# A change to a kernel

A Trainium2 kernel in raw Bass. Each change is traced through the code before it is run; then its result is given, and at the end why.

## The inputs

The reference program's inputs, by name, type and shape:

~~~text
x: float32 [6250, 160]
src: int32 [100000]
dst: int32 [100000]
edge_attr_10: float32 [100000, 10]
edge_attr_12: float32 [100000, 12]
edge_attr_3: float32 [100000, 3]
edge_attr_4: float32 [100000, 4]
edge_attr_64: float32 [100000, 64]
edge_attr_8: float32 [100000, 8]
node_vec1: float32 [6250, 1]
node_vec1_n2: float32 [6250, 1]
node_vec1_n3: float32 [6250, 1]
L0_gnn_W_sc0: float32 [64, 64]
L0_gnn_W_sc1: float32 [32, 32]
L0_gnn_W_l1_0: float32 [64, 64]
L0_gnn_W_l1_1: float32 [32, 32]
L0_gnn_W_fc1: float32 [12, 100]
L0_gnn_W_fc2: float32 [100, 192]
L0_gnn_W_l2_0: float32 [96, 64]
L0_gnn_W_l2_1: float32 [96, 32]
L1_gnn_Ws_sc_a: float32 [64, 64]
L1_gnn_Wv_sc_a: float32 [32, 32]
L1_gnn_Ws_sc_c: float32 [64, 64]
L1_gnn_Wv_sc_c: float32 [32, 32]
L1_gnn_Ws_l1_a: float32 [64, 64]
L1_gnn_Wv_l1_a: float32 [32, 32]
L1_gnn_Ws_l1_c: float32 [64, 64]
L1_gnn_Wv_l1_c: float32 [32, 32]
L1_gnn_W_fc1: float32 [10, 100]
L1_gnn_W_fc2: float32 [100, 192]
L1_gnn_Ws_l2_a: float32 [96, 96]
L1_gnn_Wv_l2_a: float32 [96, 96]
L1_gnn_Ws_l2_c: float32 [96, 96]
L1_gnn_Wv_l2_c: float32 [96, 96]
L1_gnn_Ws_l3: float32 [96, 64]
L1_gnn_Wv_l3: float32 [96, 32]
L2_gnn_W_skip0: float32 [64, 96]
L2_gnn_W_skip1: float32 [32, 32]
L2_gnn_W_nl0: float32 [64, 64]
L2_gnn_W_nl1: float32 [32, 32]
L2_gnn_W_fc1: float32 [64, 64]
L2_gnn_W_fc2: float32 [64, 224]
L2_gnn_W_out_s: float32 [96, 96]
L2_gnn_W_out_v: float32 [128, 32]
L3_gnn_sc_w0: float32 [64, 64]
L3_gnn_sc_w1: float32 [32, 32]
L3_gnn_lin1_w0: float32 [64, 64]
L3_gnn_lin1_w1: float32 [32, 32]
L3_gnn_fc_w1: float32 [8, 64]
L3_gnn_fc_w2: float32 [64, 192]
L3_gnn_lin2_w0: float32 [96, 64]
L3_gnn_lin2_w1: float32 [96, 32]
L3_gnn_lin3_w: float32 [96, 1]
~~~

## The kernel

This version passes the check below. Parts that the changes do not touch are left out, as marked.

~~~python
from contextlib import ExitStack
import numpy as np
import concourse.bass as bass
from concourse import mybir
F32 = mybir.dt.float32
I32 = mybir.dt.int32
BF16 = mybir.dt.bfloat16
U16 = mybir.dt.uint16
ALU = mybir.AluOpType
ACT = mybir.ActivationFunctionType
N = 6250
E = 100000
D = 160
BN = 123
NB = 51
NPAD = BN * NB
LAST = N - (NB - 1) * BN
EC = 782
EPAD = 128 * EC
NOKEY = NPAD - 1
G = 4
GE = 128 * G
NG = 252
ROWS = EPAD + GE
RA, RB = 36, 72
CHA, CHB = 34, 16
NCHA = EC // CHA
SB0, SB1 = 102, 140
NT0 = 25
SLOOP = NT0 * 8
NMIN, NMAX = (NT0 + 1, 50), (31, NG // 4 - 1)
assert SB0 + 2 * SLOOP + 2 * SB1 == EC and EC % CHA == 0
BLK, LAG = 4, 10
NEV, SKB = 5, 8
EARLY = 36
LASTB = [(0, 7), (7, 17), (17, 29), (29, 42), (42, NB)]
OUT_SP, OUT_ACT = [(0, 7), (7, 17), (17, 29), (35, 42), (47, NB - 1)], [(29, 35), (42, 47)]
ND, KT = 13, 3
NBK = -(-NB // BLK)
def chunks(c0, n):
    return [(c, min(CHB, c0 + n - c)) for c in range(c0, c0 + n, CHB)]
BCH = [chunks(0, SB0), chunks(SB0 + SLOOP, SB1), chunks(SB0 + 2 * SLOOP + SB1, SB1)]
BL0 = [SB0, SB0 + SLOOP + SB1]
MAGIC = 12582912.0
C_S, C_X = float(np.sin(np.pi / 8)), float(np.cos(np.pi / 8))
R3 = float(np.sqrt(3.0))
LAYERS = [
# ... lines 48 to 52 left out
YC, SRCC, LOCC = 30, 34, 35
SHC, DSTC, LOCB, POSC = 64, 69, 70, 71
_INS = [
# ... lines 56 to 64 left out
def program(nc, A, out):
    ctx = ExitStack()
    with ctx:
        def sb(name, shape, dt=F32):
            return ctx.enter_context(nc.sbuf_tensor(name, shape, dt))
        def sem(name):
            return ctx.enter_context(nc.semaphore(name))
        TA = nc.dram_tensor("TA", (ROWS, RA), F32).ap()
        TB = nc.dram_tensor("TB", (ROWS, RB), F32).ap()
        PB = nc.dram_tensor("PB", (EPAD, RB - 64), F32).ap()
        HT = nc.dram_tensor("HT", (NPAD, D), F32).ap()
        SC = nc.dram_tensor("SC", (NPAD, 192), F32).ap()
        X = sb("X", [BN, NB, D])
        ACC = sb("ACC", [128, NB * 4 * BN])
        WK = sb("WK", [128, 11736])
        NP = WK[:, 8704:11736]
        PS = ctx.enter_context(nc.psum_tensor("PS", [128, 4096], F32))
# ... lines 82 to 85 left out
        SA, SCC = sb("SA", [BN, NB]), sb("SCC", [BN, NB])
        STT = sb("STT", [BN, NB, 6])
        MV = sb("MV", [BN, NB, 2])
        VE, RS, NM = sb("VE", [BN, NB]), sb("RS", [BN, NB]), sb("NM", [BN, NB])
        ANG, KK, SNC = sb("ANG", [BN, NB]), sb("KK", [BN, 2, NB]), sb("SNC", [BN, 2, NB])
        TI = [sb("TIA", [64, 256], I32), sb("TIB", [64, 256], I32)]
        BKO = [sb("BKOA", [128, 256]), sb("BKOB", [128, 256])]
        NIF = sb("NIF", [1, 1])
        NI = [sb("NIA", [1, 1], I32), sb("NIB", [1, 1], I32)]
        FLG = sb("FLG", [1, 1], I32)
        WS = [sb("WS0", [64, 128]), sb("WS1", [128, 128]), sb("WS2", [64, 160]), sb("WS3", [64, 128])]
        KV = [sb("KV0", [96, 192]), sb("KV1", [96, 2, 192]), sb("KV2", [96, 192]), sb("KV3", [96, 192])]
        F1 = [sb(f"F1_{l}", [128 if l == 2 else p["kf"], p["hid"]]) for l, p in enumerate(LAYERS)]
        FB = [sb(f"FB{l}", [112 if l == 3 else 6 * p["kf"], p["hid"]], BF16) if l != 2 else None
# ... lines 100 to 108 left out
        OS = [ACC[0:96, 24000 + o:24000 + o + n] for o, n in ((0, 64), (64, 128), (192, 96), (288, 64))]
        OV = [ACC[0:p, 24352 + o:24352 + o + n] for o, n, p in ((0, 32, 96), (32, 64, 96), (96, 32, 128), (128, 32, 96))]
        OS[1], OV[1] = (t.rearrange("p (a n) -> p a n", a=2) for t in (OS[1], OV[1]))
        WO = [sb(f"WO{l}", [p["ch"], p["nch"], (160, 320, 192, 161)[l]]) for l, p in enumerate(LAYERS)]
        L3W = sb("L3W", [96, 1])
        ZERO = sb("ZERO", [128, 1])
        RSC = sb("RSC", [128, 2])
        def wk(a, n, p=128):
            return WK[0:p, a:a + n]
# ... lines 118 to 123 left out
        PX = ACC[:, 0:EC * (RB - 64)].rearrange("p (c f) -> p c f", f=RB - 64)
# ... lines 125 to 130 left out
        LT, ONE = NP[:, 0:128], NP[:, 128:256]
        CNT, INC, OFF = (NP[:, 256 + i * NB:256 + (i + 1) * NB] for i in range(3))
        CF = NP[:, 410:411]
        GI, CMP, BASF = NP[:, 640:896], NP[0:NB, 896:1152], NP[:, 1152:1408]
        GRP, DD, DDB, NGF = NP[0:NB, 411:412], NP[0:NB, 412:413], NP[0:NB, 1408:1536], NP[0:1, 413:414]
        ICC = NP[0:NB, 414:415]
        at = 0
        def take(n, p=128):
            nonlocal at
            v = WK[0:p, at:at + n]
            at += n
            return v
        TT = [take(G * RB) for _ in range(4)]
        TS = [WK[:, u * G * RA:(u + 1) * G * RA] for u in range(8)]
        gb = [take(G * D) for _ in range(2)]
        ET = [take(GE // 2) for _ in range(2)]
        HR = take(3 * GE + 2 * G * 32)
        HH = [[HR[:, i * w:(i + 1) * w] for i in range(2)] for w in (GE, GE, GE // 2, GE // 2)]
        g3 = [HR[:, GE + i * G * D:GE + (i + 1) * G * D] for i in range(2)]
        ga = [ACC[:, NB * 3 * BN + i * G * D:NB * 3 * BN + (i + 1) * G * D] for i in range(2)]
        GB = [[t.rearrange("p (t f) -> p t f", t=G) for t in gb + (ga, ga, [], g3)[l]] for l in range(4)]
        OH = [take(G * BN).rearrange("p (t f) -> p t f", t=G) for _ in range(2)]
        MS = [take(G * 480) for _ in range(2)]
# ... lines 154 to 161 left out
        XS = [twf[:, i * 144:(i + 1) * 144].bitcast(BF16).rearrange("p (t f) -> p t f", t=G) for i in range(4)]
        XR = twf[:, 576:624].rearrange("p (t f) -> p t f", t=G)
        txf = tx.rearrange("p t c f -> p (t c f)")
        tuf = [HR[:, 3 * GE:3 * GE + 2 * G * 32], txf[:, 0:2 * G * 32]]
        TU = [[tuf[k][:, i * G * 32:(i + 1) * G * 32].rearrange("p (t f) -> p t f", t=G) for i in range(2)]
              for k in (0, 0, 0, 1)]
        tt1 = [HR[:, 2 * GE:2 * GE + G * 64], ACC[:, NB * 3 * BN + EARLY * D:NB * 3 * BN + EARLY * D + G * 64]]
        TW = [[t.rearrange("p (t f) -> p t f", t=G) for t in (tt0, x)] for x in (tt1[0], tt1[0], tt0, tt1[1])]
        SL = [tx.rearrange("p t c f -> p (t c f)")[:, u * RB:(u + 2) * RB] for u in range(4)]
# ... lines 171 to 176 left out
        EVL = [EV0, EV1, EV1, EV1]
        SK = [WK[0:BN, 4480 + i * SKB * 192:4480 + (i + 1) * SKB * 192].rearrange("p (j d) -> p j d", j=SKB) for i in range(2)]
        OUTB = WK[0:BN, 0:NB * 161].rearrange("p (j d) -> p j d", j=NB)
        SKE = ACC[0:BN, NB * 3 * BN:NB * 3 * BN + EARLY * D].rearrange("p (j d) -> p j d", j=EARLY)
        SKL = WK[0:BN, NB * 161:NB * 161 + (NB - EARLY) * D].rearrange("p (j d) -> p j d", j=NB - EARLY)
        OO = [WK[0:BN, 2432 + i * 192:2624 + i * 192] for i in range(2)]
        SG = [WK[0:BN, 2816 + i * 96:2912 + i * 96] for i in range(2)]
        FP = [WK[0:BN, 3008 + i * 160:3168 + i * 160] for i in range(2)]
        hz = [WK[0:BN, 3328 + i * 320:3648 + i * 320] for i in range(2)]
        RW = [NP[0:96, 1856 + i * 96:1952 + i * 96] for i in range(4)]
        RWT = [NP[0:96, 2368 + i * 96:2464 + i * 96] for i in range(4)]
        RW3s, RW3v = NP[0:96, 2880:2944], NP[0:96, 2944:2976]
        def bank(i, n=512, p=128):
            return PS[0:p, i * 512:i * 512 + n]
# ... lines 191 to 197 left out
        psA = [bank(6), bank(7)]
# ... lines 199 to 225 left out
            def __init__(self, l):
                self.L = [sem(f"e{l}_L{i}") for i in range(4)]
                self.G = [sem(f"e{l}_G{i}") for i in range(2 if l == 2 else 4)]
                self.H = [sem(f"e{l}_H{i}") for i in range(2)] if l == 2 else None
                self.T, self.E, self.F1, self.S, self.F2, self.M, self.A, self.V, self.D, self.N = (
                    sem(f"e{l}_{n}") for n in ("T", "E", "F1", "S", "F2", "M", "A", "V", "D", "N"))
        EG = [Edge(l) for l in range(4)]
        block = ctx.enter_context(nc.Block())
        NKEYS = 2
        loads = []
        def kron(l, a, col, W):
            t = KV[l][:, a, :] if l == 1 else KV[l][:, :]
            for c in range(3):
                loads.append((t[32 * c:32 * c + 32, col + 32 * c:col + 32 * c + 32], W))
# ... lines 240 to 281 left out
        def ended(lo, t):
            j = t - 1 if lo == 2 else t
            return j // BLK if 0 <= j < NB and (j % BLK == BLK - 1 or j == NB - 1) else None
# ... lines 285 to 291 left out
        def htile(l, j):
            return slice(j * BN, (j + 1) * BN)
        def stored(ln, j):
            k = j % NEV
            return 16 * sum((2 if x >= 2 else 1) * sum(1 for y in range(j if x == ln else NB) if y % NEV == k)
                            for x in range(ln + 1))
        def all_stored(ln):
            return [16 * sum((2 if x >= 2 else 1) * sum(1 for y in range(NB) if y % NEV == k) for x in range(ln + 1))
                    for k in range(NEV)]
        def store(eng, ln, j):
            ev, sm = EVL[ln][j % NEV], s_hd[j % NEV]
            eng.wait_ge(s_ev, ln * NB + j + 1)
            eng.dma_start(HT[htile(ln, j), :], ev[:, 0:160]).then_inc(sm, 16)
            if ln >= 2:
                k = 192 if ln == 2 else 160
                eng.dma_start(SC[htile(ln, j), 0:k], ev[:, 160:160 + k]).then_inc(sm, 16)
        def put(eng, j0, j1):
            eng.wait_ge(s_xo, NB * 3 + j1)
            eng.dma_start(out[j0 * BN:j1 * BN, :].rearrange("(j p) d -> p j d", p=BN), X[:, j0:j1, :]).then_inc(s_out, 16)
        @block.sync
        def _(eng):
# ... lines 313 to 324 left out
            for T, R in ((TA, RA), (TB, RB)):
                eng.dma_start(T[EPAD:ROWS, :].rearrange("(p t) f -> p (t f)", p=128), zero[:, 0:G * R]).then_inc(s_zf, 16)
            eng.wait_ge(s_zf, 32)
            k = 0
# ... lines 329 to 334 left out
            eng.wait_ge(s_tb, 1)
            eng.dma_start(PB.rearrange("(p c) f -> p (c f)", p=128), ACC[:, 0:EC * (RB - 64)]).then_inc(s_px, 16)
            eng.wait_ge(s_px, 16)
            ev = A["eb"].rearrange("(p c) f -> p c f", p=128)
            pv = PB.rearrange("(p c) f -> p c f", p=128)
            def rows_b(t, c, m, sm):
                st = t[:, 0:m * RB].rearrange("p (c f) -> p c f", f=RB)
                eng.dma_start(st[:, :, 0:64], ev[:, c:c + m, :] if isinstance(c, int) else ev[:, bass.ds(c, m), :])\
                   .then_inc(sm, 16)
                eng.dma_start(st[:, :, 64:RB], pv[:, c:c + m, :] if isinstance(c, int) else pv[:, bass.ds(c, m), :])\
                   .then_inc(sm, 16)
            for c, m in BCH[0]:
# ... lines 347 to 353 left out
            for l, p in enumerate(LAYERS):
                e, b = EG[l], 0 if p["t"] == "A" else 1
                R, T = (RA, TA) if b == 0 else (RB, TB)
                eng.wait_ge(s_tab, 1 if b == 0 else 2)
# ... lines 358 to 362 left out
                eng.wait_ge(s_bk, NKEYS)
                n = eng.value_load(NI[b][0:1, 0:1], min_val=NMIN[b], max_val=NMAX[b])
                U = 4 if l == 2 else 8
                def load(i, u):
                    if l == 2:
                        eng.wait_ge(e.M, i * 4 + (u + 1))
                        eng.wait_ge(e.N, i * 4 + (u + 1))
                    else:
                        k = i * 8 if i is n else i * 8 + (u - 3)
                        eng.wait_ge(e.M, 4 if isinstance(i, int) else k)
                        eng.wait_ge(e.N, 4 if isinstance(i, int) else k)
                    r = eng.value_load(TI[b][32:33, bass.ds(i * U + (u + 1), 1)], min_val=0, max_val=EPAD)
                    eng.dma_start(TT[u][:, 0:G * R] if l == 2 else TS[u],
                                  T[bass.ds(r, GE), :].rearrange("(p t) f -> p (t f)", t=G)).then_inc(e.L[u if l == 2 else u // 2], 16)
                if l < 2:
                    def slot(i, u):
                        if not isinstance(i, int) or l or u >= 4:
                            eng.wait_ge(s_bs[u % 4], i * 32 + (u // 4 * 16 + 32 * NT0 * l))
                            eng.sem_inc(s_sep, 1)
                        rows_b(SL[u % 4], i * 8 + (BL0[l] + u), 1, s_bl[u % 4])
                    for u in range(8):
# ... lines 384 to 393 left out
                if l == 3:
# ... lines 395 to 399 left out
                    with eng.Fori(0, EARLY // 2) as i:
                        for u in range(8):
                            load(i + 1, u)
                            if u % 4 == 3:
                                eng.dma_start(SKE[:, bass.ds(i * 2 + u // 4, 1), :],
                                              SC[bass.ds(i * (2 * BN) + u // 4 * BN, BN), 0:160]
                                              .rearrange("(j p) d -> p j d", j=1)).then_inc(s_ske, 16)
                with eng.Fori((NT0, NT0, 0, EARLY // 2 + 1)[l], n) as i:
# ... lines 408 to 421 left out
                    def skip_rows(q):
                        m = min(SKB, NB - q * SKB)
                        eng.dma_start(SK[q % 2][:, 0:m, :],
                                      SC[q * SKB * BN:(q * SKB + m) * BN, 0:192].rearrange("(j p) d -> p j d", p=BN))\
                           .then_inc(s_sk[q % 2], 16)
# ... lines 427 to 435 left out
                if l == 3:
                    eng.sem_inc(s_tl, 1)
                    eng.wait_ge(s_le, 4)
            for j0, j1 in OUT_SP:
# ... lines 440 to 444 left out
        def _(eng):
# ... lines 446 to 457 left out
            eng.affine_select(out=ident[:, :], in_=ident[:, :], compare_op=ALU.not_equal, fill=1.0, base=0,
                              pattern=[[-1, 128]], channel_multiplier=1).then_inc(s_gm, 1)
            eng.affine_select(out=LT, in_=LT, compare_op=ALU.is_gt, fill=0.0, base=0,
                              pattern=[[1, 128]], channel_multiplier=-1).then_inc(s_gm, 1)
            eng.memset(zero, 0.0).then_inc(s_gm, 1)
            eng.memset(ONE, 1.0).then_inc(s_g, 1)
            for t in WO:
                eng.memset(t[:, :, :], 0.0).then_inc(s_wz, 1)
            eng.memset(ZERO[:, :], 0.0).then_inc(s_wz, 1)
            eng.iota(iota1[:, :], [[1, BN]], base=1, channel_multiplier=0,
                     allow_small_or_imprecise_dtypes=True).then_inc(s_g, 1)
            eng.iota(GI[:, :], [[1, 256]], base=-1, channel_multiplier=0,
                     allow_small_or_imprecise_dtypes=True).then_inc(s_gm, 1)
            k = 0
            def fill(st, sl):
                eng.tensor_copy(st[:, :, SRCC:SRCC + 1].bitcast(I32), keyB[:, sl].unsqueeze(2)).then_inc(s_prep, 1)
                eng.tensor_scalar(st[:, :, LOCC:LOCC + 1], keyA[:, sl].unsqueeze(2), 1.0, None, ALU.add).then_inc(s_prep, 1)
            def place(T, ps, st, sm):
                for q in range(st.shape[1]):
                    eng.indirect_dma_start(out=T[:, :], out_offset=bass.IndirectOffsetOnAxis(ap=ps(q), axis=0),
                                           in_=st[:, q, :], in_offset=None).then_inc(sm, 16)
            eng.wait_ge(s_key, 32)
            eng.wait_ge(s_fl, 1)
            flag = eng.value_load(FLG[0:1, 0:1], min_val=0, max_val=EPAD)
            TAv = TA[0:EPAD, :].rearrange("(p c) f -> p (c f)", p=128)
            for case in range(2):
                with eng.If_eq(flag.val, 0) if case == 0 else eng.If_ne(flag.val, 0):
                    if case == 1:
                        eng.wait_ge(s_pos, 1)
                    for k in range(NCHA):
# ... lines 488 to 496 left out
                        if k >= 1:
                            eng.wait_ge(s_ra[(k - 1) % 2], 16 * ((k - 1) // 2 + 1) * (1 if case == 0 else CHA))
                            eng.sem_inc(s_free, 1)
                    k = NCHA - 1
                    eng.wait_ge(s_ra[k % 2], 16 * (k // 2 + 1) * (1 if case == 0 else CHA))
                    eng.sem_inc(s_free, 1)
            eng.wait_ge(s_zf, 32)
            eng.sem_inc(s_tab, 1)
# ... lines 505 to 522 left out
            for l, p in enumerate(LAYERS):
                e, b = EG[l], 0 if p["t"] == "A" else 1
                R, vc = (RA, SRCC) if b == 0 else (RB, DSTC)
                if l == 0:
                    eng.wait_ge(s_bk, NKEYS)
                    eng.wait_ge(s_px, 16)
                    eng.memset(ACC[:, 0:NB * p["nch"] * BN], 0.0).then_inc(s_az, 1)
                elif l <= 2:
                    move(BCH[l], stageM)
# ... lines 532 to 540 left out
                def follow(i, u):
                    eng.wait_ge(e.A, i * 8 + (u + 1))
                    eng.sem_inc(s_sep, 1)
                def gather(i, u, first=False):
                    idx = TS[u].rearrange("p (t f) -> p t f", t=G)
                    eng.wait_ge(e.L[u // 2], i * 32 + 32)
                    eng.wait_ge(e.M, i * 8 + (u + 1))
                    eng.sem_inc(s_sep, 1)
                    if first:
                        follow(i, u)
                    for t in range(G):
                        eng.indirect_dma_start(
                            out=GB[l][u % 4][:, t, :], out_offset=None, in_=HT[:, :],
                            in_offset=bass.IndirectOffsetOnAxis(ap=idx[:, t, vc:vc + 1].bitcast(I32), axis=0))\
                           .then_inc(e.G[u % 4], 16)
                def gather_b(i, u):
                    idx = TT[u][:, 0:G * R].rearrange("p (t f) -> p t f", t=G)
                    eng.wait_ge(e.L[u], i * 16 + 16)
                    eng.wait_ge(e.M, i * 4 + (u + 3))
                    eng.sem_inc(s_sep, 1)
                    for t in range(G):
                        eng.indirect_dma_start(
                            out=GB[2][u % 2][:, t, :], out_offset=None, in_=HT[:, :],
                            in_offset=bass.IndirectOffsetOnAxis(ap=idx[:, t, vc:vc + 1].bitcast(I32), axis=0))\
                           .then_inc(e.H[u % 2] if t == G - 1 else e.G[u % 2], 16)
                def scatter(i, u):
                    st = SL[u % 4][:, 0:RB].rearrange("p (c f) -> p c f", f=RB)
                    eng.wait_ge(s_bl[u % 4], i * 64 + (u // 4 * 32 + 64 * NT0 * l + 32))
                    eng.sem_inc(s_sep, 1)
                    if u % 2 == 0:
                        follow(i, u)
                    place(TB, lambda q: st[:, q, POSC:POSC + 1].bitcast(I32), st, s_bs[u % 4])
# ... lines 573 to 599 left out
        def _(eng):
# ... lines 601 to 603 left out
            for b in range(NKEYS):
# ... lines 605 to 607 left out
                if b == 0:
                    eng.matmul(psO[1][:, 72:73], ONE, CF, start=True, stop=True)
                eng.matmul(psO[1][0:NB, 64:65], CNT, ONE[:, 0:1], start=True, stop=True).then_inc(s_cp, 1)
                eng.wait_ge(s_gc, b + 1)
                eng.matmul(psC[1][0:NB, 0:1], LT[0:NB, 0:NB], GRP, start=True, stop=True)
                eng.matmul(psC[1][:, 1:2], ONE[0:NB, :], GRP, start=True, stop=True).then_inc(s_gi, 1)
                eng.wait_ge(s_gd, b + 1)
                eng.matmul(psC[0][:, 0:256], ONE[0:NB, :], CMP, start=True, stop=True)
                eng.matmul(psC[0][:, 256:512], DDB, CMP, start=True, stop=True).then_inc(s_gq, 1)
            eng.wait_ge(s_w, 16 * len(loads))
            for i in range(4):
# ... lines 619 to 696 left out
            for l, p in enumerate(LAYERS):
# ... lines 698 to 701 left out
                R = RA if b == 0 else RB
# ... lines 703 to 706 left out
                U = 4 if l == 2 else 8
# ... lines 708 to 743 left out
                def edge_f1_b(i, u, d):
                    q = (u + d) % 2
                    eng.wait_ge(e.E, i * 4 + (u + d + 1))
                    if not (isinstance(i, int) and i * 4 + u + d == 0):
                        eng.wait_ge(e.S, i * 4 + (u + d))
                    eng.sem_inc(s_sep, 1)
                    for a in (0, 64):
                        m = eng.matmul(psHH[a // 64][a:a + 64, :], F1[l][a:a + 64, :], ET[q][a:a + 64, 0:256],
                                       start=True, stop=True)
                    m.then_inc(e.F1, 1)
                def edge_f1(i, u, d):
                    g, q = u + d, (u + d) % 2
                    eng.wait_ge(e.E, i * 8 + (g - q + 2 if l == 3 else g + 1))
                    if not (isinstance(i, int) and g - (q if l == 3 else 0) == 0):
                        eng.wait_ge(e.S, i * 8 + (g - q if l == 3 else g))
                    eng.sem_inc(s_sep, 1)
                    if l < 2:
                        m = eng.matmul(psP[0:hid, :], FB[l][:, :], ET[q].bitcast(BF16)[0:6 * kf_, 0:GE], start=True, stop=True)
                    else:
                        for a in (0, 64):
                            m = eng.matmul(psPH[q][a // 64][a:a + 64, :], FB[l][a:a + 48, :],
                                           ET[q].bitcast(BF16)[a:a + 48, 0:256], start=True, stop=True)
                    m.then_inc(e.F1, 1)
                def edge_f2(i, u, d):
                    g, q = u + d, (u + d) % 2
                    eng.wait_ge(e.S, i * U + (g + 1))
                    eng.wait_ge(e.M, i * U + (g + 3))
                    if l < 2:
                        for t in range(G):
                            m = eng.matmul(psW[q][:, t, 0:wn], HH[l][q][0:hid, t * 128:(t + 1) * 128], F2[l][:, :],
                                           start=True, stop=True)
                    else:
                        for t in range(2):
                            for a in (0, 64):
                                m = eng.matmul(psW[q][:, a // 32 + t, 0:wn], HH[l][q][a:a + 64, t * 128:(t + 1) * 128],
                                               F2[l][a:a + 64, :], start=True, stop=True)
                    m.then_inc(e.F2, 1)
                def edge_a(i, u):
                    q = u % 2
                    ms = MS[q][:, 0:G * nm].rearrange("p (t f) -> p t f", t=G)
                    eng.wait_ge(e.M, i * U + (u + 5))
                    eng.wait_ge(e.N, i * U + (u + 5))
                    eng.wait_ge(e.V, i * U + (u + 1))
                    for k in range(nch):
                        for t in range(G):
                            m = eng.matmul(psA[q][0:ch, k * BN:(k + 1) * BN], ms[:, t, k * ch:(k + 1) * ch], OH[q][:, t, :],
                                           start=(t == 0), stop=(t == G - 1))
                    m.then_inc(e.A, 1)
                eng.wait_ge(s_wo, 16 * len(places))
                if l == 2:
                    tfeat_b(0, 0, 0)
                    tfeat_b(0, 0, 1)
# ... lines 796 to 800 left out
                    tfeat(0, 0, 0)
                    tfeat(0, 1, 0)
                    edge_f1(0, 0, 0)
                    edge_f1(0, 1, 0)
                    tfeat(0, 2, 0)
                    tfeat(0, 3, 0)
                    edge_f2(0, 0, 0)
                    edge_f2(0, 1, 0)
                eng.wait_ge(s_az, l + 1)
                eng.matmul(psA[1][0:ch, 0:nch * BN], ACC[0:1, 0:ch], ACC[0:1, 0:nch * BN], start=True, stop=True).then_inc(e.A, 1)
                if l == 2:
                    with eng.Fori(0, n) as i:
                        for u in range(4):
                            edge_f2(i, u, 1)
                            edge_f1_b(i, u, 2)
                            edge_a(i, u)
                            tfeat_b(i, u, 3)
                    eng.wait_ge(e.T, n * 4 + 3)
                    eng.wait_ge(e.F2, n * 4 + 1)
# ... lines 820 to 838 left out
        def _(eng):
# ... lines 840 to 845 left out
                def root(k):
                    eng.wait_ge(s_ve, ln * NBK + k + 1)
                    sl = slice(k * BLK, min(NB, (k + 1) * BLK))
                    eng.activation(VE[:, sl], VE[:, sl], ACT.Sqrt).then_inc(s_sd, 1)
# ... lines 850 to 862 left out
                def evac(j):
                    base = ln * NB
                    eng.wait_ge(s_po, base + j + 1)
                    if stored(ln, j):
                        eng.wait_ge(s_hd[j % NEV], stored(ln, j))
                    if base + max(j - NEV + 1, 0):
                        eng.wait_ge(s_xn, base + max(j - NEV + 1, 0))
                    w = 352 if ln == 2 else 320
                    eng.activation(EVL[ln][j % NEV][:, 0:w], nR[j % 2][0:BN, 0:w], ACT.Copy,
                                   scale=Z1[:, j:j + 1] if ln in (0, 3) else 1.0).then_inc(s_ev, 1)
                def gate(j):
                    eng.wait_ge(s_o, j + 1)
                    if j >= 2:
                        eng.wait_ge(s_xo, 2 * NB + j - 1)
                    eng.activation(SG[j % 2], OO[j % 2][:, 0:96], ACT.Sigmoid).then_inc(s_sg, 1)
                def clear(j):
                    if j == 0:
                        eng.wait_ge(s_wz, 5)
                        if lo == 1:
                            a = NB * LAYERS[1]["nch"] * BN
                            eng.activation(ACC[:, a:], ZERO[:, :].to_broadcast([128, NB * BN]), ACT.Copy)
                    eng.wait_ge(s_oo, lo * NB + j + 1)
                    m = LAYERS[lo]["nch"] * BN
                    x = eng.activation(ACC[:, j * m:(j + 1) * m], ZERO[:, :].to_broadcast([128, m]), ACT.Copy)
                    if j == NB - 1:
                        x.then_inc(s_az, 1)
                def spare(j):
                    eng.wait_ge(s_oo, lo * NB + j + 1)
                    eng.activation(OUTB[:, j, :], psO[j % 4][0:BN, 0:161], ACT.Copy).then_inc(s_ox, 1)
                def wave(k):
                    eng.wait_ge(s_an, k + 1)
                    sl = slice(*LASTB[k])
                    eng.activation(SNC[:, :, sl], SNC[:, :, sl], ACT.Sin).then_inc(s_sn, 1)
# ... lines 896 to 924 left out
            for l, p in enumerate(LAYERS):
# ... lines 926 to 930 left out
                U = 4 if l == 2 else 8
                def edge_e(i, u, d):
                    g, q = u + d, (u + d) % 2
                    eng.wait_ge(e.T, i * U + (g + 1 if l == 2 else g - q + 2))
                    if not (isinstance(i, int) and g < 2):
                        eng.wait_ge(e.F1, i * U + (g - 1))
                    if l < 2:
                        m = eng.activation(ET[q].bitcast(BF16)[0:6 * kf_, 0:GE], psQ[0:6 * kf_, q * 512:q * 512 + 512], ACT.Copy)
                    elif l == 2:
                        m = eng.activation(ET[q][:, 0:256], psT[:, 0:256], ACT.Copy)
                    else:
                        m = eng.activation(ET[q].bitcast(BF16)[:, 0:256], psQ[:, q * 256:q * 256 + 256], ACT.Copy)
                    m.then_inc(e.E, 1)
                def edge_s(i, u, d):
                    g, q = u + d, (u + d) % 2
                    eng.wait_ge(e.F1, i * U + (g + 1))
                    if not (isinstance(i, int) and g < 2):
                        eng.wait_ge(e.F2, i * U + (g - 1))
                    hh = HH[l][q]
                    if l < 2:
                        m = eng.activation(hh[0:hid, :], psP[0:hid, :], p["fn"], scale=p["scale"])
                    else:
                        for a in (0, 64):
                            o = (psHH if l == 2 else psPH[q])[a // 64]
                            m = eng.activation(hh[a:a + 64, 0:256], o[a:a + 64, :], p["fn"], scale=p["scale"])
                    m.then_inc(e.S, 1)
                edge_e(0, 0, 0)
                edge_e(0, 0, 1)
                edge_s(0, 0, 0)
                edge_s(0, 0, 1)
                def edge_n(i, u):
                    q = u % 2
                    R, y1 = (RB, SHC) if l == 2 else (RA, YC + 1)
                    tb = (TT[u][:, 0:G * R] if l == 2 else TS[u]).rearrange("p (t f) -> p t f", t=G)
                    m4 = MS[q][:, 0:G * (96 + 3 * vb)].rearrange("p (t f) -> p t f", t=G)
                    eng.wait_ge(e.D, i * (U * ND) + (u * ND + KT))
                    for t in range(G):
                        for c in range(3):
                            m = eng.activation(m4[:, t, 96 + vb * c:160 + vb * c], TW[l][q][:, t, :], ACT.Copy,
                                               scale=tb[:, t, y1 + c:y1 + c + 1])
                    m.then_inc(e.N, 1)
                with eng.Fori(0, n) as i:
                    if l == 2:
                        for u in range(4):
                            edge_n(i, u)
                            edge_e(i, u, 2)
                            edge_s(i, u, 2)
                    else:
                        for u in (0, 2, 4, 6):
                            edge_e(i, u, 2)
                            edge_e(i, u + 1, 2)
                            if l == 3:
                                edge_n(i, u)
                            edge_s(i, u, 2)
                            edge_s(i, u + 1, 2)
                            if l < 2:
                                edge_n(i, u)
                            edge_n(i, u + 1)
                eng.wait_ge(s_le, l + 1)
                phase(l, l + 1 if l < 3 else None)
        @block.vector
        def _(eng):
            own = 0
            def v(ins):
                nonlocal own
                own += 1
                ins.then_inc(s_d, 1)
                return own
            def w_(k=None):
                eng.wait_ge(s_d, own if k is None else k)
# ... lines 1001 to 1003 left out
            def rank(ps, b, sm):
                k = 0
                v_ = 0
                for q in range(NB):
                    t = (cum, kf)[q % 2]
                    eng.tensor_tensor_scan(t, masks[:, q, :], z16, OFF[:, q:q + 1], ALU.add, ALU.add).then_inc(sm, 1)
                    v_ += 1
                    eng.wait_ge(sm, v_)
                    eng.copy_predicated(pos, masks[:, q, :].bitcast(U16), t).then_inc(sm, 1)
                    v_ += 1
                eng.wait_ge(sm, v_)
                eng.tensor_copy(ps, pos).then_inc(s_pos, 1)
            for b, key in enumerate((keyA, keyB)):
# ... lines 1017 to 1063 left out
                w_()
                eng.tensor_scalar(TI[b][32:33, :], BASF[32:33, :], 0.0, float(EPAD), ALU.max, ALU.min).then_inc(s_bk, 1)
                eng.wait_ge(s_bk, b + 1)
                if b == 0:
# ... lines 1068 to 1102 left out
            def mul(t, c):
                v(eng.tensor_scalar(t, t, float(c), None, ALU.mult))
# ... lines 1105 to 1139 left out
            w_()
            for l in (0, 1, 3):
                v(eng.tensor_tensor(FP3[l][2], FR[l], FP3[l][1], ALU.subtract))
            w_()
            eng.sem_inc(s_ws, 1)
            def phase(lo, ln):
                if ln is not None:
                    eng.sem_inc(EG[ln].M, 4)
                    eng.sem_inc(EG[ln].V, 1)
                    eng.sem_inc(EG[ln].A, 3)
                def stats(k):
                    js = range(k * BLK, min(NB, (k + 1) * BLK))
                    sl = slice(js[0], js[-1] + 1)
                    if lo is not None:
                        eng.wait_ge(s_xo, lo * NB + js[-1] + 1)
                    for j in js:
                        v(eng.bn_stats(STT[:, j, :], X[:, j, :]))
                    w_()
                    for j in js:
                        v(eng.bn_aggr(MV[:, j, :], STT[:, j, :]))
                    w_()
                    eng.tensor_scalar(VE[:, sl], MV[:, sl, 1], 1e-5, None, ALU.add).then_inc(s_ve, 1)
                def norm(k):
                    sl = slice(k * BLK, min(NB, (k + 1) * BLK))
                    eng.wait_ge(s_sd, ln * NBK + k + 1)
                    v(eng.reciprocal(RS[:, sl], VE[:, sl]))
                    w_()
                    eng.scalar_tensor_tensor(out=NM[:, sl], in0=MV[:, sl, 0], scalar=-1.0, in1=RS[:, sl],
                                             op0=ALU.mult, op1=ALU.mult).then_inc(s_st, 1)
                def hscale(j):
                    eng.wait_ge(s_h, NB + j + 1)
                    if j >= 2:
                        eng.wait_ge(s_tp, NB + j - 1)
                    for c0, m in ((0, 64), (64, 96)):
                        o = hz[j % 2][:, 2 * c0:2 * c0 + 2 * m].rearrange("p (a f) -> p a f", a=2)
                        x = eng.tensor_tensor(o, h[j % 4][:, c0:c0 + m].unsqueeze(1).to_broadcast([BN, 2, m]),
                                              ZZ[:, :, j:j + 1].to_broadcast([BN, 2, m]), ALU.mult)
                    x.then_inc(s_hz, 1)
                def hcopy(j):
                    base = ln * NB
                    eng.wait_ge(s_tp, base + j + 1)
                    if base + j >= 2:
                        eng.wait_ge(s_po, base + j - 1)
                    t, o = hT[j % 2], nT[j % 2].rearrange("p (a n) -> p a n", a=4)
                    r, a = (128, 3) if ln == 1 else (64, 2)
                    eng.tensor_copy(t[0:r, 0, 0:BN], o[0:r, 0, 0:BN])
                    eng.tensor_copy(t[0:96, 1:a, 0:BN], o[0:96, 1:a, 0:BN]).then_inc(s_ht, 1)
                def xnode(j):
                    eng.wait_ge(s_ev, ln * NB + j + 1)
                    if ln < 2:
                        eng.tensor_tensor(X[:, j, :], X[:, j, :], EVL[ln][j % NEV][:, 160:320], ALU.add).then_inc(s_xn, 1)
                    else:
                        eng.sem_inc(s_xn, 1)
# ... lines 1193 to 1217 left out
                def fin2(j):
                    eng.wait_ge(s_sg, j + 1)
                    o, s, f = OO[j % 2], SG[j % 2], FP[j % 2]
                    v(eng.tensor_tensor(f[:, 0:64], o[:, 0:64], s[:, 0:64], ALU.mult))
                    v(eng.tensor_tensor(f[:, 64:160].rearrange("p (c w) -> p c w", c=3),
                                        o[:, 96:192].rearrange("p (c w) -> p c w", c=3),
                                        s[:, 64:96].unsqueeze(1).to_broadcast([BN, 3, 32]), ALU.mult))
                    w_()
                    eng.tensor_tensor(X[:, j, :], X[:, j, :], f, ALU.add).then_inc(s_xo, 1)
# ... lines 1227 to 1283 left out
            for l, p in enumerate(LAYERS):
# ... lines 1285 to 1288 left out
                R = RA if b == 0 else RB
                yc, lc = (YC, LOCC) if b == 0 else (SHC, LOCB)
                eng.wait_ge(s_az, l + 1)
                eng.wait_ge(s_bk, NKEYS)
                n = eng.value_load(NI[b][0:1, 0:1], min_val=NMIN[b], max_val=NMAX[b])
                ch, na = p["ch"], p["nch"] * BN
                acc = ACC[0:ch, 0:NB * na].rearrange("p (j f) -> p j f", j=NB)
                def parts(u):
                    c0, kf = p["c0"], p["kf"]
                    ef = TS[u].rearrange("p (t f) -> p t f", t=G)[:, :, c0:c0 + kf]
                    x, xr = XS[u % 4], XR[:, :, 0:kf]
                    hh = x[:, :, 0:3 * kf].rearrange("p t (a f) -> p t a f", a=3)
                    mm = x[:, :, 3 * kf:5 * kf].rearrange("p t (a f) -> p t a f", a=2)
                    return (lambda: eng.tensor_copy(hh, ef.unsqueeze(2).to_broadcast([128, G, 3, kf])),
                            lambda: eng.tensor_tensor(xr, ef, x[:, :, 0:kf], ALU.subtract),
                            (lambda: eng.tensor_copy(mm, xr.unsqueeze(2).to_broadcast([128, G, 2, kf])),
                             lambda: eng.tensor_tensor(x[:, :, 5 * kf:6 * kf], xr, x[:, :, 3 * kf:4 * kf], ALU.subtract)))
                if l != 2:
# ... lines 1307 to 1312 left out
                    for u in range(4):
                        eng.wait_ge(e.L[u // 2], 32)
                        x0, x1, x2 = parts(u)
                        for x in (x0, x1) + x2:
                            v(x())
                            w_()
                    eng.sem_inc(s_xp, 1)
                U = 4 if l == 2 else 8
                def bucket(i, u):
                    return eng.value_load(TI[b][0:1, bass.ds(i * U + u, 1)], min_val=0, max_val=NB - 1)
                def add(i, u, q, j):
                    eng.wait_ge(e.A, i * U + (u + 4))
                    eng.tensor_tensor(acc[:, bass.ds(j, 1), :], acc[:, bass.ds(j, 1), :],
                                      psA[q][0:ch, 0:na].unsqueeze(1), ALU.add).then_inc(e.V, 1)
                with eng.Fori(0, n) as i:
                    for u in range(U):
                        q = u % 2
                        tb = (TT[u][:, 0:G * R] if l == 2 else TS[u]).rearrange("p (t f) -> p t f", t=G)
                        m4 = MS[q][:, 0:G * nm].rearrange("p (t f) -> p t f", t=G)
                        mv = m4[:, :, 96:nm].rearrange("p t (c f) -> p t c f", c=3)
                        gu = GB[l][u % len(GB[l])]
                        e0 = gu[:, :, 0:64]
                        e1 = gu[:, :, 64:160].rearrange("p t (c f) -> p t c f", c=3)
                        W = psW[q]
                        done = 0
                        def op(ins):
                            nonlocal done
                            ins.then_inc(e.D, 1)
                            done += 1
                            return done
                        def need(k):
                            eng.wait_ge(e.D, i * (U * ND) + (u * ND + k))
                        y1 = tb[:, :, yc + 1:yc + 4] if l != 2 else tb[:, :, yc:yc + 3]
                        y1b = y1.unsqueeze(3)
                        if l == 2:
                            eng.wait_ge(e.L[u], i * 16 + 16)
                        else:
                            eng.wait_ge(e.L[u // 2], i * 32 + 32)
                        eng.wait_ge(e.A, i * U + (u + 3))
                        op(eng.scalar_tensor_tensor(out=OH[q], in0=iota1[:, :].unsqueeze(1).to_broadcast([128, G, BN]),
                                                    scalar=BKO[b][:, bass.ds(i * U + (u + 1), 1)],
                                                    in1=tb[:, :, lc:lc + 1].to_broadcast([128, G, BN]),
                                                    op0=ALU.add, op1=ALU.is_equal))
                        if l == 2:
                            eng.wait_ge(e.G[q], i * 96 + (u // 2 * 48 + 48))
                            eng.wait_ge(e.H[q], i * 32 + (u // 2 * 16 + 16))
                        else:
                            eng.wait_ge(e.G[u % 4], i * 128 + (u // 4 * 64 + 64))
                        if l != 2:
                            y0 = tb[:, :, yc:yc + 1]
# ... lines 1363 to 1392 left out
                        else:
# ... lines 1394 to 1399 left out
                            kw = op(eng.tensor_tensor(tw[:, :, 0:3, :], e1,
                                                      W[:, :, 192:224].unsqueeze(2).to_broadcast([128, G, 3, 32]), ALU.mult))
                            op(eng.tensor_tensor(m4[:, :, 0:64], W[:, :, 0:64], e0, ALU.mult))
                            j = bucket(i, u)
# ... lines 1404 to 1410 left out
                            k1 = op(eng.tensor_tensor(mv[:, :, :, 96:128], tw[:, :, 1:4, :],
                                                      tb[:, :, yc + 2:yc + 5].unsqueeze(3).to_broadcast([128, G, 3, 32]),
                                                      ALU.mult))
                            k2 = op(eng.tensor_tensor(tx, tw[:, :, 2:5, :],
                                                      tb[:, :, yc + 1:yc + 4].unsqueeze(3).to_broadcast([128, G, 3, 32]),
                                                      ALU.mult))
                            need(kr)
                            op(eng.tensor_tensor(m4[:, :, 64:96], W[:, :, 160:192], tq[q], ALU.mult))
                            op(eng.tensor_tensor(mv[:, :, :, 64:96], e1,
                                                 W[:, :, 128:160].unsqueeze(2).to_broadcast([128, G, 3, 32]), ALU.mult))
                            need(k2)
                            op(eng.tensor_tensor(mv[:, :, :, 96:128], mv[:, :, :, 96:128], tx, ALU.subtract))
                            need(done)
                            eng.sem_inc(e.M, 1)
                        assert done == ND, done
                        add(i, u, 1 - q, j)
                j = eng.value_load(TI[b][0:1, bass.ds(n * U, 1)], min_val=0, max_val=NB - 1)
                eng.wait_ge(e.A, n * U + 4)
                eng.wait_ge(e.V, n * U + 1)
                eng.wait_ge(e.F1, n * U + 2)
                eng.wait_ge(e.F2, n * U + (1 if l == 2 else 2))
                eng.wait_ge(e.T, n * U + (3 if l == 2 else 4))
                if l < 2:
                    for u in range(4):
                        eng.wait_ge(s_bs[u], 32 * NT0 * (l + 1))
                eng.tensor_tensor(acc[:, bass.ds(j, 1), :], acc[:, bass.ds(j, 1), :],
                                  psA[1][0:ch, 0:na].unsqueeze(1), ALU.add).then_inc(s_le, 1)
                eng.wait_ge(s_le, l + 1)
                phase(l, l + 1 if l < 3 else None)
def kernel(**inputs):
# ... lines 1441 to 1445 left out
    def rows(t, n):
        return _np.concatenate([t, _np.zeros((n - t.shape[0],) + t.shape[1:], t.dtype)])
    def key(t):
        return _np.concatenate([t, _np.full((EPAD - E,), NOKEY, t.dtype)])
    host = dict(a)
    order = _np.concatenate([_np.arange(64), 64 + _np.arange(96).reshape(32, 3).T.ravel()])
# ... lines 1452 to 1454 left out
    ea = _np.concatenate([a["edge_attr_12"], a["edge_attr_10"], a["edge_attr_8"], a["edge_attr_4"],
                          _np.zeros((E, 2), a["x"].dtype)], axis=1)
    host["ea"] = rows(ea, EPAD)
    host["eb"] = rows(a["edge_attr_64"], EPAD)
    host["e3"] = _np.concatenate([a["edge_attr_3"], _np.ones((EPAD - E, 3), a["x"].dtype)])
    for n, s in (("z1", "node_vec1"), ("z2", "node_vec1_n2"), ("z3", "node_vec1_n3")):
        host[n] = _np.ascontiguousarray(rows(a[s], NPAD).reshape(NB, BN).T)
    nc = _bacc.Bacc("TRN2", target_bir_lowering=False, num_devices=1)
    arrays, args = {}, {}
    for name in _INS:
        t = host[name]
        arrays[f"in_{name}"] = t
        args[name] = nc.dram_tensor(f"in_{name}", t.shape, _mybir.dt.from_np(t.dtype), kind="ExternalInput").ap()
    o = nc.dram_tensor("out_0", (N, D), _mybir.dt.float32, kind="ExternalOutput").ap()
# ... lines 1469 to 1474 left out
~~~

## The check

Each version is built for the chip and then run in the instruction-level simulator with its race detector on. The run must end, and the outputs must be finite and agree with the reference within bounds. A version can fail by a data race, a semaphore race, a deadlock, NaN or inf, wrong values, a read of memory that it has not written, or a refusal by the build. The simulator fills memory that was never written with NaN and refuses most reads of bytes that still belong to an earlier tile.

## Change 1, to the kernel above

~~~diff
--- before.py
+++ after.py
@@ -371,7 +371,7 @@
                         k = i * 8 if i is n else i * 8 + (u - 3)
                         eng.wait_ge(e.M, 4 if isinstance(i, int) else k)
                         eng.wait_ge(e.N, 4 if isinstance(i, int) else k)
-                    r = eng.value_load(TI[b][32:33, bass.ds(i * U + (u + 1), 1)], min_val=0, max_val=EPAD)
+                    r = eng.value_load(TI[b][32:33, bass.ds(i * U + (u + 2), 1)], min_val=0, max_val=EPAD)
                     eng.dma_start(TT[u][:, 0:G * R] if l == 2 else TS[u],
                                   T[bass.ds(r, GE), :].rearrange("(p t) f -> p (t f)", t=G)).then_inc(e.L[u if l == 2 else u // 2], 16)
                 if l < 2:
@@ -466,7 +466,7 @@
             eng.memset(ZERO[:, :], 0.0).then_inc(s_wz, 1)
             eng.iota(iota1[:, :], [[1, BN]], base=1, channel_multiplier=0,
                      allow_small_or_imprecise_dtypes=True).then_inc(s_g, 1)
-            eng.iota(GI[:, :], [[1, 256]], base=-1, channel_multiplier=0,
+            eng.iota(GI[:, :], [[1, 256]], base=-2, channel_multiplier=0,
                      allow_small_or_imprecise_dtypes=True).then_inc(s_gm, 1)
             k = 0
             def fill(st, sl):
@@ -783,7 +783,7 @@
                     ms = MS[q][:, 0:G * nm].rearrange("p (t f) -> p t f", t=G)
                     eng.wait_ge(e.M, i * U + (u + 5))
                     eng.wait_ge(e.N, i * U + (u + 5))
-                    eng.wait_ge(e.V, i * U + (u + 1))
+                    eng.wait_ge(e.V, i * U + (u + (1 if l == 2 else 2)))
                     for k in range(nch):
                         for t in range(G):
                             m = eng.matmul(psA[q][0:ch, k * BN:(k + 1) * BN], ms[:, t, k * ch:(k + 1) * ch], OH[q][:, t, :],
@@ -807,6 +807,8 @@
                     edge_f2(0, 0, 0)
                     edge_f2(0, 1, 0)
                 eng.wait_ge(s_az, l + 1)
+                if l != 2:
+                    eng.matmul(psA[0][0:ch, 0:nch * BN], ACC[0:1, 0:ch], ACC[0:1, 0:nch * BN], start=True, stop=True).then_inc(e.A, 1)
                 eng.matmul(psA[1][0:ch, 0:nch * BN], ACC[0:1, 0:ch], ACC[0:1, 0:nch * BN], start=True, stop=True).then_inc(e.A, 1)
                 if l == 2:
                     with eng.Fori(0, n) as i:
@@ -982,9 +984,9 @@
                             if l == 3:
                                 edge_n(i, u)
                             edge_s(i, u, 2)
-                            edge_s(i, u + 1, 2)
                             if l < 2:
                                 edge_n(i, u)
+                            edge_s(i, u + 1, 2)
                             edge_n(i, u + 1)
                 eng.wait_ge(s_le, l + 1)
                 phase(l, l + 1 if l < 3 else None)
@@ -1146,7 +1148,7 @@
                 if ln is not None:
                     eng.sem_inc(EG[ln].M, 4)
                     eng.sem_inc(EG[ln].V, 1)
-                    eng.sem_inc(EG[ln].A, 3)
+                    eng.sem_inc(EG[ln].A, 3 if ln == 2 else 2)
                 def stats(k):
                     js = range(k * BLK, min(NB, (k + 1) * BLK))
                     sl = slice(js[0], js[-1] + 1)
@@ -1319,9 +1321,10 @@
                     eng.sem_inc(s_xp, 1)
                 U = 4 if l == 2 else 8
                 def bucket(i, u):
-                    return eng.value_load(TI[b][0:1, bass.ds(i * U + u, 1)], min_val=0, max_val=NB - 1)
+                    return eng.value_load(TI[b][0:1, bass.ds(i * U + (u + 1 if l == 2 else u), 1)], min_val=0, max_val=NB - 1)
                 def add(i, u, q, j):
-                    eng.wait_ge(e.A, i * U + (u + 4))
+                    if l == 2:
+                        eng.wait_ge(e.A, i * U + (u + 4))
                     eng.tensor_tensor(acc[:, bass.ds(j, 1), :], acc[:, bass.ds(j, 1), :],
                                       psA[q][0:ch, 0:na].unsqueeze(1), ALU.add).then_inc(e.V, 1)
                 with eng.Fori(0, n) as i:
@@ -1350,7 +1353,7 @@
                             eng.wait_ge(e.L[u // 2], i * 32 + 32)
                         eng.wait_ge(e.A, i * U + (u + 3))
                         op(eng.scalar_tensor_tensor(out=OH[q], in0=iota1[:, :].unsqueeze(1).to_broadcast([128, G, BN]),
-                                                    scalar=BKO[b][:, bass.ds(i * U + (u + 1), 1)],
+                                                    scalar=BKO[b][:, bass.ds(i * U + (u + 2), 1)],
                                                     in1=tb[:, :, lc:lc + 1].to_broadcast([128, G, BN]),
                                                     op0=ALU.add, op1=ALU.is_equal))
                         if l == 2:
@@ -1423,10 +1426,15 @@
                             need(done)
                             eng.sem_inc(e.M, 1)
                         assert done == ND, done
-                        add(i, u, 1 - q, j)
-                j = eng.value_load(TI[b][0:1, bass.ds(n * U, 1)], min_val=0, max_val=NB - 1)
+                        add(i, u, 1 - q if l == 2 else q, j)
+                if l != 2:
+                    j = eng.value_load(TI[b][0:1, bass.ds(n * U, 1)], min_val=0, max_val=NB - 1)
+                    eng.wait_ge(e.A, n * U + 4)
+                    eng.tensor_tensor(acc[:, bass.ds(j, 1), :], acc[:, bass.ds(j, 1), :],
+                                      psA[0][0:ch, 0:na].unsqueeze(1), ALU.add).then_inc(e.V, 1)
+                j = eng.value_load(TI[b][0:1, bass.ds(n * U + 1, 1)], min_val=0, max_val=NB - 1)
                 eng.wait_ge(e.A, n * U + 4)
-                eng.wait_ge(e.V, n * U + 1)
+                eng.wait_ge(e.V, n * U + (1 if l == 2 else 2))
                 eng.wait_ge(e.F1, n * U + 2)
                 eng.wait_ge(e.F2, n * U + (1 if l == 2 else 2))
                 eng.wait_ge(e.T, n * U + (3 if l == 2 else 4))
~~~

### Trace

1. Hunks in diff order.
- SP `load`: row read from `TI[b][32:33]` at column g+2 instead of g+1 (g = i*U+u).
- GpSimd `GI`: iota base -1 → -2.
- PE `edge_a`: V threshold g+1 → g+2 for l != 2.
- PE before the loop: for l != 2, a second zero matmul, into `psA[0]` (bank 6), which increments A.
- ACT: for l < 2, `edge_n(i, u)` moves before `edge_s(i, u + 1, 2)`.
- DVE `phase`: A seeded with 2 instead of 3, except 3 for ln == 2.
- DVE `bucket`/`add`: l == 2 reads column g+1; the A wait stays only for l == 2.
- DVE `OH`: `BKO` column g+2.
- DVE tail: for l != 2, `add` uses `q` and an extra add from `psA[0]` is made; last bucket column nU+1; V wait nU+2 for l != 2.

2. Column map. Column k of `TI` and `BKO` now belongs to group k-2. Group g sits at g+2, which is what `load` and `OH` use. For l == 2, `add` at trip g takes `psA[1-q]`, group g-1, column g+1: matches. For l != 2 it takes `psA[q]`, group g-2, column g: matches. Tail: column nU is group nU-2 (even, `psA[0]`), and column nU+1 is group nU-1 (`psA[1]`). All match. Part of the code that turns `GI` into `TI` is left out; the visible matmuls sum `CMP` per column, and the row value is clamped by `ALU.max, ALU.min`. Columns 0 and 1 carry negative groups, as column 0 did before. Whatever bucket within 0..NB-1 they give, the tile added there is zero.

3. Do the indices leave the 256 columns? `BKO` reaches (n-1)*8+7+2 = n*8+1 = 249 at n = 31, and 62*4+1 = 249 for l == 2. `load` at group n (`if i is n`) waits `e.M >= n*8`, meaning trip n*8-5 is over, whose slot is TS[3]. This fits u = 0..3, with column 31*8+5 = 253. A load at (n, 7) would already have been column 256 in the passing code. For l == 2, a load of group 62*4+3 reads column 253. The exact post-loop calls are left out, but the wait fits only the first four slots.

4. Semaphore A, l != 2. The seed is 2 and the two zero matmuls bring it to 3 and 4. `edge_a(g)` brings it to g+5. Trip 0 waits A >= 3: the `psA[0]` zero tile is complete. Trip 1 waits A >= 4: `psA[1]` is complete. Trip 2 waits 5: `edge_a(0)`. Trip 100 waits 103: `edge_a(98)`, the tile `add` reads. So does removing the wait in `add` expose an unfinished tile? No: `eng.wait_ge(e.A, i * U + (u + 3))` before `OH`, on the same engine, names exactly group g-2. For l == 2 the seed 3 plus one matmul still makes 4.

5. Semaphore V, l != 2. The seed is 1, and `add` of trip g makes it g+2. `edge_a(g)` overwrites `psA[q]`, last read by `add` at trip g, so threshold g+2 is exact. While `add(g)` reads bank q, PE may run `edge_a(g-1)` in the other bank, so they do not collide. Can this wait form a circle? `add(g)` needs A >= g+3, from `edge_a(g-2)`, already earlier on PE, and `edge_a(g)` waited M >= g+5 (trip g's increment of M) before too. There is no circle.

6. Accumulator read-after-write on DVE. Trip g and trip g-1 may hit the same bucket. Before, A >= g+4 implied `edge_a(g-1)`, which had waited V >= g. Now A >= g+3 implies `edge_a(g-2)`, which waited V >= g: the same set of adds, 0..g-2. Add g-1 is followed by the D-counted ops of trip g and `need(k2)`; the Trainium skill says the DVE queue is strict FIFO, so those later completions cover it. At the tail, A >= nU+4 implies `edge_a(nU-1)`, which waited V >= nU+1, so every loop add is over before the first tail add. The second waits V >= nU+2, after the first. Closed.

7. Did the removed wait protect anything else? After `add(g-1)` the old code knew A >= g+3, and the next instruction group, `OH` of trip g, waits A >= g+3. MS and OH slots are rewritten only after that, with `edge_a(g-2)` finished. The last trip is followed by A >= nU+4. Nothing else is lost.

8. The new matmul into bank 6: who touched it in the node phase? PE has already run `edge_f1(0, 0, 0)`, which waits `e.E >= 1` (2 for l == 3). ACT issues `edge_e` only after its phase, and ACT is FIFO, so ACT's PSUM reads are over. DVE's phase reads precede `eng.sem_inc(s_xp, 1)`, after repeated `w_()`. The matching wait in `tfeat` is left out, but `tfeat` reads XS that only this path writes. Even without relying on it, the loads' `XS` producer must come first. Other edge banks: `psA` is banks 6 and 7, while the widths used by `psW`, `psQ` and `psP` fit six banks if `psQ` holds bf16 transposes; their definitions are left out. Shapes: nch*BN is at most 492 columns, one bank, with start set. Operands lie in `ACC[0:1]`, zeroed before `s_az >= l+1`. They are initialised.

9. Seed 2 and GpSimd `follow`. It waits A >= g+1. With g = 0 the seed suffices; g = 2 now needs the first zero matmul. That matmul needs `s_az` and PE's prologue. For l == 0 and l == 3, `s_az` comes from GpSimd memsets earlier on its queue; for l = 1, from ACT `clear`. PE's visible prologue waits E/S/M and `s_wo` only, with M seeded 4 and `edge_f2` needing 3 and 4. No gather is in that chain. Increments of A are DVE's seed in the phase and then PE's in order. DVE's first A wait is after its own seed, so 3 cannot be met by anything but the first zero matmul.

10. ACT reorder, l < 2. `edge_n(u)` waits D for the first three ops of trip u. Does that need `edge_s(u+3)`? Its S value u+4 is used by `edge_f2(u+3)` and `edge_f1(u+4)`. `edge_f2(u+3)` also waits M >= u+6, so trip u+1 is done, past `edge_n(u)`'s condition. `edge_f1(u+3)` needs S >= u+3, from `edge_s(u+2)`, still ahead of `edge_n(u)`. `edge_f1(u+4)` belongs to the next pair; the PE loop order is left out, but trip u only needs `edge_a(u-2)` and `edge_f2(u)`, two pairs earlier. No cycle appears. The MS and HH regions written by the swapped pair are guarded by D and F2 respectively, unchanged.

11. Tail consumers: `s_le` is incremented only by the last add, which follows V >= nU+2, so ACT and PE see both tail adds. Any hidden V wait at an older value would still be met.

12. Weighing. The column shift, the A/V counts and both tails agree for all four layers. The riskiest new access is the zero matmul into `psA[0]` against node-phase readers of bank 6, closed by `eng.wait_ge(e.E, ...)` in `edge_f1` and by `s_xp`; the riskiest unordered-looking read, `add` without its A wait, is closed by the `OH` wait at g+3. The remaining doubt is the hidden PE loop order and the hidden `load` calls. The forecast is that the version passes.

Verdict before the run: it passes the check (chance of passing: 86 in 100).

### Result

The version failed with a data race.

~~~text
RaceCondition: Single-core race (core 0)
WRITE(ACC) without proper synchronization with prior op READ(ACC) which is PE instruction #255, but this WRITE is only synchronized with PE instructions through #254.
Prior Instruction I-8539 :  PE Matmult out=[dt.float32@PS_set+3584:[[4096, 128], [1, 369]]] in=[dt.float32@ACC_set:[[25092, 1], [1, 369]], dt.float32@ACC_set:[[25092, 1], [1, 128]]] start_tensor_calc=True stop_tensor_calc=True tile_size=(32, 128) tile_position=(0, 0)  update:S[e0_A]++1
Current Instruction I-16527 : DVE TensorTensor out=[dt.float32@ACC_set:R[DVE_tmp_16532][[25092, 128], [1, 369]]] in=[dt.float32@ACC_set:R[DVE_tmp_16532][[25092, 128], [1, 369]], dt.float32@PS_set+3072:[[4096, 128], [1, 369]]] op=AluOpType.add  update:S[e0_V]++1
~~~

## Trying a fix

The message sets a WRITE of `ACC` by a DVE TensorTensor (update `e0_V`, input `PS_set+3072`, so `psA[0]`) against a READ of `ACC` by PE instruction #255, whose output `PS_set+3584` is `psA[1]`. That READ is the second zero matmul, which takes `ACC[0:1, ...]` as operands; DVE is ordered only through #254, the added zero matmul. The seed 2 becomes 3 at #254 and 4 at #255. The change lets `add` run without its A wait for `l != 2`, so trip 0 has only A >= 3 from before `OH`, and its dynamic bucket may cover those operand bytes. A repair can supply A >= 4 before the first `add`. One wait ahead of the loop does so for layers 0, 1 and 3; layer 2 keeps its own wait, and later trips wait for 4 or more.

~~~diff
--- before.py
+++ after.py
@@ -1328,4 +1328,6 @@
                     eng.tensor_tensor(acc[:, bass.ds(j, 1), :], acc[:, bass.ds(j, 1), :],
                                       psA[q][0:ch, 0:na].unsqueeze(1), ALU.add).then_inc(e.V, 1)
+                if l != 2:
+                    eng.wait_ge(e.A, 4)
                 with eng.Fori(0, n) as i:
                     for u in range(U):
~~~

With A >= 4 seen, both zero matmuls have finished reading `ACC` before any `add` writes it. The count is reachable: seed 2 plus two increments, and the printed PE prologue waits on nothing that DVE's loop produces; `edge_f2` needs M of 3 and 4, met by the seed. The steady loop keeps its thresholds. The remaining risk is a second fault hidden by this one, in bank 6 at a later layer or in the unprinted PE order. Chance of passing: 85 in 100.

The patched version passed the check.

By the counts, the patch orders both zero matmuls of layers 0, 1 and 3 before every `add` there, and the run that passed reported no race; the patched version was not run on a chip. It cures the fault and keeps the change. Placed ahead of the loop, the wait also holds trip 0's `OH` and products behind the second zero matmul; the race itself needs only trip 0's `add` held. The moved `edge_n` line was not tested alone.

## Why change 1 failed

The deciding rule, from the message, is that a write must be ordered after an earlier read of the same bytes. Before the change, trip 0's `add` waited A >= 4, after the only zero matmul. The code shows no damage to values: trip 1 waits A >= 4, so only trip 0's add can come early, and it writes zeros over zeros. `edge_a(0)` cannot change `psA[0]` first, since it waits V >= 2.

The trace in hindsight. Step 7 failed. It asked whether the removed wait protected anything else, checked only MS and OH slots, and ended "Nothing else is lost." Step 4 had already counted that trip 0's A >= 3 covers just the `psA[0]` matmul. Step 8 had seen that the operands lie in `ACC[0:1]`, but asked only who writes them before, never who writes them after. Step 12 repeated the error by closing `add` with the `OH` wait, which covers the PSUM tile and not the other matmul's read of `ACC`.

The count in step 6, adds 0 to g-2 covered before and after, is right.

To carry over. When a semaphore wait is removed because an earlier one covers the tile being consumed, list every access on the other engine that the old threshold also covered, including a priming matmul's operand reads from the buffer about to be written. Recount this at trip 0, where the seeds and the priming increments differ from the steady state.
